# A change to a kernel

A Trainium2 kernel in raw Bass. Each change is traced through the code before it is run; then its result is given, and at the end why.

## The inputs

From the reference program:

~~~python
kernel_name = 'mk_adaln_d1_jaxref_r4_52f4b9'
_drawn_inputs = setup_inputs
def setup_inputs(seed: int=0):
    np.random.seed(seed)
    _w = jnp.asarray
    def _L0_attn_setup():
        import jax, jax.numpy as jnp
        import numpy as np
        EPS = 1e-15
        HEAD_DIM = 32
        PAD_VAL = 1.0
        key = jax.random.key(seed)
        k1, k2, k3, k4 = jax.random.split(key, 4)
        B, N, C = (2, 1024, 512)
        s = 1.0 / np.sqrt(C).astype(np.float32)
        x = jax.random.normal(k1, (B, N, C), jnp.float32)
        w_qkv = jax.random.normal(k2, (3 * C, C), jnp.float32) * s
        w_proj = jax.random.normal(k3, (C, C), jnp.float32) * s
        b_proj = jax.random.normal(k4, (C,), jnp.float32) * 0.01
        return {'x': x, 'w_qkv': w_qkv, 'w_proj': w_proj, 'b_proj': b_proj}
    _L0_attn_in = _L0_attn_setup()
    def _L0_ffn_setup():
        import jax, jax.numpy as jnp
        import numpy as np
        TOP_K = 2
        key = jax.random.key(seed)
        ks = jax.random.split(key, 4)
        G, S, F, E, H = (4, 512, 512, 8, 512)
        return {'x': jax.random.normal(ks[0], (G, S, F), dtype=jnp.float32), 'router_logits': jax.random.normal(ks[1], (F, E), dtype=jnp.float32) * 0.02, 'gating_einsum': jax.random.normal(ks[2], (E, 2, H, F), dtype=jnp.float32) * 0.02, 'linear': jax.random.normal(ks[3], (E, H, F), dtype=jnp.float32) * 0.02, 'per_expert_scale': jnp.ones((E,), dtype=jnp.float32), 'router_scale': jnp.ones((F,), dtype=jnp.float32)}
    _L0_ffn_in = _L0_ffn_setup()
    _L0_c = _w((lambda *s: np.random.randn(*s).astype(np.float32) * 0.05)(2, 512))
    _L0_wmod = _w((lambda *s: np.random.randn(*s).astype(np.float32) * 0.05)(512, 6 * 512) * 512 ** (-0.5))
    _d = {'L0_attn_x': _L0_attn_in['x'], 'L0_attn_w_qkv': _L0_attn_in['w_qkv'], 'L0_attn_w_proj': _L0_attn_in['w_proj'], 'L0_attn_b_proj': _L0_attn_in['b_proj'], 'L0_ffn_router_logits': _L0_ffn_in['router_logits'], 'L0_ffn_gating_einsum': _L0_ffn_in['gating_einsum'], 'L0_ffn_linear': _L0_ffn_in['linear'], 'L0_ffn_per_expert_scale': _L0_ffn_in['per_expert_scale'], 'L0_ffn_router_scale': _L0_ffn_in['router_scale'], 'L0_c': _L0_c, 'L0_wmod': _L0_wmod}
    _x0 = _d['L0_attn_x']
    _d['L0_attn_x'] = jax.random.normal(jax.random.fold_in(jax.random.key(seed), 1), (2, 4096, 512), dtype=_x0.dtype)
    del _x0
    return _d
def setup_inputs(seed=0):
    import zlib
    import numpy as np
    out = dict(_drawn_inputs(seed))
    spreads = {'L0_ffn_per_expert_scale': (1.0, 0.6), 'L0_ffn_router_scale': (1.0, 0.6)}
    factors = {'L0_attn_w_qkv': 8.0,
     'L0_attn_w_proj': 7.993,
     'L0_attn_b_proj': 8.0,
     'L0_ffn_router_logits': 6.807,
     'L0_ffn_gating_einsum': 5.853,
     'L0_ffn_linear': 5.858,
     'L0_c': 4.628,
     'L0_wmod': 4.646}
    for name, (base, spread) in spreads.items():
        noise = np.random.default_rng([zlib.crc32(name.encode()), seed]).standard_normal(out[name].shape)
        drawn = base * np.exp(spread * noise) if base else spread * noise
        out[name] = jnp.asarray(drawn.astype(out[name].dtype))
    for name, factor in factors.items():
        out[name] = (out[name] * factor).astype(out[name].dtype)
    return out
~~~

## The kernel

This version passes the check below. Parts that the changes do not touch are left out, as marked.

~~~python
from contextlib import ExitStack
import numpy as np
import concourse.bass as bass
from concourse import mybir
F32 = mybir.dt.float32
F32R = mybir.dt.float32r
BF16 = mybir.dt.bfloat16
I32 = mybir.dt.int32
U32 = mybir.dt.uint32
ALU = mybir.AluOpType
ACT = mybir.ActivationFunctionType
AX = mybir.AxisListType
P = 128
B, S, C = 2, 4096, 512
E, H = 8, 512
HEAD = 32
BLK = 32
NT = B * S
FC = C // P
GT = 512
TPG = GT // P
NG = NT // GT
GPB = NG // B
HG = C // P
# ... lines 25 to 36 left out
CAP = NT + P
ROW = 528
W_AT, TOK_AT = C, C + E
# ... lines 40 to 48 left out
SCAT = 16 * 2
PASSES = ((0, 0), (0, 1), (1, 0))
def at_least(eng, sem, value):
    if isinstance(value, int) and value <= 0:
        return
    eng.wait_ge(sem, value)
class Steps:
    def __init__(self, eng, sem, each):
        self.eng, self.sem, self.each = eng, sem, each
    def begin(self, turn, missing=0):
        self.base, self.n, self.at = turn * self.each - missing, 0, {}
    def did(self, ins, name=None):
        self.n += 1
        self.at[name] = self.n
        ins.then_inc(self.sem, 1)
    def after(self, name, wait=at_least):
        wait(self.eng, self.sem, self.base + self.at[name])
    def settle(self, wait=at_least):
        wait(self.eng, self.sem, self.base + self.n)
    def end(self, missing=0):
        assert self.n == self.each - missing, (self.n, self.each)
def build(nc, x, c_t, wmod, wqkv, wproj, b_proj, r_w, r_scale, pes, moe_w, out):
    qd = nc.dram_tensor("q_rows", (NG * P, FC * GT), F32, kind="Internal").ap()
    wd = nc.dram_tensor("expert_split", (E * QPE * P, 2 * QW), F32, kind="Internal").ap()
    mod_d = nc.dram_tensor("mod_rows", (B, 4 * C), F32, kind="Internal").ap()
    xs = nc.dram_tensor("expert_rows", (E * CAP + P, ROW), F32, kind="Internal").ap()
    ad = nc.dram_tensor("act_rows", (RING * P, H), F32, kind="Internal").ap()
    keep, ph1, ph2, ph3 = ExitStack(), ExitStack(), ExitStack(), ExitStack()
    def sb(stack, name, shape, dt, side=None):
        return stack.enter_context(nc.sbuf_tensor(name, shape, dt, side=side) if side else nc.sbuf_tensor(name, shape, dt))
    def sem(name):
        return keep.enter_context(nc.semaphore(name))
    bank = [keep.enter_context(nc.psum_tensor(f"bank{i}", [P, 512], F32)) for i in range(8)]
    ident = sb(keep, "ident", [P, P], F32)
    before = sb(keep, "before", [P, P], BF16)
    ones = sb(keep, "ones", [P, P], BF16)
    headmask = sb(keep, "headmask", [P, P], F32)
    iota_e = sb(keep, "iota_e", [P, E], F32)
    list_at = sb(keep, "list_at", [P, E], F32)
    lane = sb(keep, "lane", [P, 1], F32)
    item_no = sb(keep, "item_no", [P, ITEMS], F32)
# ... lines 90 to 96 stand in the diff
    ksums = sb(keep, "ksums", [P, B, FC, BLK], F32)
    rw = sb(keep, "rw", [P, FC, BLK], F32)
    rscale = sb(keep, "rscale", [P, FC], F32)
    pes_bc = sb(keep, "pes_bc", [P, E], F32)
    next_row = sb(keep, "next_row", [P, E], F32)
    tok_no = sb(keep, "tok_no", [P, TPG], F32)
    tables = sb(keep, "tables", [P, 3, ITEMS], I32)
    add_f = sb(keep, "add_f", [P, E], F32)
    padrow = sb(keep, "padrow", [P, ROW], F32)
    pad_to = sb(keep, "pad_to", [P, E], U32)
# ... lines 107 to 137 left out
    kvp = [sb(ph2, f"kvp_{k}", [P, B, FC, C], F32R) for k in ("hi", "lo")]
    def tile2(name, dt=F32R):
        return sb(ph2, name, [P, FC, GT], dt)
    on = [[tile2("on0_hi"), tile2("on0_lo")]]
    qb = [tile2(f"qb{i}", F32) for i in range(2)]
    xb = [sb(ph2, "xb0", [P, TPG, C], F32)]
    on.append([tile2("on1_hi"), tile2("on1_lo")])
    xb.append(sb(ph2, "xb1", [P, TPG, C], F32))
    den_eps = sb(ph2, "den_eps", [P, 1], F32)
    ln_eps = sb(ph2, "ln_eps", [P, 1], F32)
    part_r = sb(ph2, "part_r", [P, P], F32R)
    bias_r = sb(ph2, "bias_r", [P, B, C], F32R)
    less_sel = sb(ph2, "less_sel", [P, P], F32)
    den = sb(ph2, "den", [P, GT], F32)
    rec0 = sb(ph2, "rec0", [P, GT], F32)
    rec = sb(ph2, "rec", [P, GT], F32)
    onf = [sb(ph2, f"onf{i}", [P, GT], F32) for i in range(HG)]
# ... lines 155 to 160 stand in the diff
    lg_t = sb(ph2, "lg_t", [P, GT], F32)
    ss = sb(ph2, "ss", [P, TPG], F32)
    off_out = sb(ph2, "off_out", [P, C], F32)
    sum2, off2, mean2 = (sb(ph2, f"rows_{i}", [P, TPG], F32) for i in ("sum", "off", "mean"))
    ve2, ln2, y2, na2, rstd2 = (sb(ph2, f"ln2_{i}", [P, TPG], F32) for i in range(5))
    ve3, ln3, y3, na3, rs3 = (sb(ph2, f"rms_{i}", [P, TPG], F32) for i in range(5))
    lg, mx, dl, ex, em, wts, pos = (sb(ph2, f"route_{i}", [P, TPG, E], F32) for i in range(7))
    oh = sb(ph2, "oh", [P, 2, TPG, E], F32)
    chosen = sb(ph2, "chosen", [P, 2, TPG, E], F32)
    ix = sb(ph2, "ix", [P, TPG, E], U32)
    mkb = sb(ph2, "mkb", [P, TPG, E], BF16)
    rn, rrn = (sb(ph2, f"sum_{i}", [P, TPG], F32) for i in range(2))
    dest = [sb(ph2, f"dest{i}", [P, 2, TPG], U32) for i in range(2)]
    cnt, ntl, cend = (sb(ph2, f"cnt_{i}", [P, E], F32) for i in range(3))
    cnti = sb(ph2, "cnti", [P, E], I32)
    ntli = sb(ph2, "ntli", [P, E], I32)
    it_e, it_r, it_t, it_k = (sb(ph2, f"it_{i}", [P, ITEMS], F32) for i in range(4))
    ph2.close()
    xrow = [sb(ph3, f"xrow{i}", [P, C], F32) for i in range(DEPTH - 2)]
    x_t = [sb(ph3, f"x_t_{k}", [P, C], F32R) for k in ("hi", "lo")]
# ... lines 181 to 184 left out
    cur_tok = [sb(ph3, f"cur_tok{i}", [P, 1], U32) for i in range(DEPTH)]
# ... lines 186 to 197 left out
    Y_B, H2_B, RB_B, D_B, R_B = bank[0:2], bank[2:4], bank[4:6], bank[6], bank[7]
    M_B = [bank[0:4], [*bank[2:4], bank[7], bank[2]]]
    ALL, HALVES = slice(0, TPG), (slice(0, TPG // 2), slice(TPG // 2, TPG))
# ... lines 201 to 219 left out
    s_k, s_ke, s_klo, s_ksum1 = sem("k_done"), sem("k_taken"), sem("k_lo_ready"), sem("k_added")
    s_zhi, s_zlo, s_zk, s_zka = sem("z_hi_ready"), sem("z_lo_ready"), sem("zk_done"), sem("zk_added")
    s_vp, s_ksb, s_saks, s_hk = sem("v_proj_weights_loaded"), sem("key_sums_spread"), sem("sa_sums_ready"), sem("hk_ready")
    s_aln = sem("scalar_ln_step")
# ... lines 224 to 230 stand in the diff
    s_onhi, s_onlo, s_y, s_bias, s_x1 = sem("on_hi_ready"), sem("on_lo_ready"), sem("proj_done"), sem("bias_ready"), sem("x1_ready")
    s_step2, s_off, s_seed2, s_aln2 = sem("vector_step2"), sem("squared_offs_ready"), sem("rstd2_seed"), sem("scalar_ln2_step")
    s_h2, s_sq, s_h2t, s_h2te = sem("h2_ready"), sem("sq_ready"), sem("h2_turned"), sem("h2t_ready")
    s_lgp, s_lgt, s_lg = sem("logits_done"), sem("logits_taken"), sem("logits_turned")
    s_var3, s_seed3, s_aln3, s_ex, s_dl = sem("rms_ready"), sem("rms_seed"), sem("scalar_rms_step"), sem("exp_ready"), sem("logits_less_max")
    s_mk, s_rank, s_ranku = sem("mask_ready"), sem("rank_done"), sem("rank_taken")
    s_rowm, s_free, s_dest = sem("row_numbers"), sem("rows_cleared"), sem("dest_ready")
    s_scat = [sem(f"tile{t}_scattered") for t in range(TPG)]
# ... lines 239 to 242 left out
    s_xr = [sem(f"rows{i}_loaded") for i in range(DEPTH)]
# ... lines 244 to 248 left out
    def wait_apart(eng, sem, value):
        at_least(eng, sem, value)
        if not isinstance(value, int):
            eng.sem_inc(s_passed, 1)
    def group_rows(t, g):
        return t[bass.ds(g * GT, GT), :].rearrange("(t p) c -> p t c", p=P)
    def has(g, ahead):
        return not isinstance(g, int) or g + ahead < NG
    def run_groups1(eng, group1, between=None):
# ... lines 258 to 275 left out
    def run_groups2(eng, group2, before_last=None):
        for g in range(NG):
            if before_last and g == NG - 1:
                before_last()
            group2(g, g % 2)
    def run_items(eng, item, ring=RING):
        for i in range(1, ring + 2):
            item(i, i % ring)
        with eng.Fori(1, (ITEMS - 3) // ring) as j:
# ... lines 285 to 287 left out
            item(i, i % ring)
    def rows_back(i):
        return 16 * (NBLK + 1) * ((i // DEPTH if isinstance(i, int) else i >> 3) + 1)
# ... lines 291 to 296 stand in the diff
        eng.wait_ge(s_qst, 16 * NG)
        eng.wait_ge(s_wst, 32 * E * QPE)
        eng.wait_ge(s_gab, B)
# ... lines 300 to 306 stand in the diff
    ITEM_STEPS = 5 + E - 1 + 11
    def store_pads(eng, experts):
        for e in experts:
            r = eng.value_load(pad_to[0:1, e:e + 1], min_val=0, max_val=E * CAP)
            eng.dma_start(xs[bass.ds(r, P), :], padrow[:, :]).then_inc(s_pad, 16)
    block = keep.enter_context(nc.Block())
    @block.sync
    def _(sp):
# ... lines 315 to 329 left out
        def load_x1(g):
            sp.wait_ge(s_T, TPG * g)
            sp.wait_ge(s_zlo, TPG * g)
            sp.dma_start(xg[:, :, :], group_rows(x, g)).then_inc(s_x, 16)
# ... lines 334 to 351 left out
        def store_expert(g, s):
            sp.wait_ge(s_elo, 2 * g + s + 1)
            for k in range(2):
                sp.dma_start(wd[bass.ds((2 * g + s) * P, P), k * QW:(k + 1) * QW], f32(sp_hl[k][:, :])).then_inc(s_wst, 16)
# ... lines 356 to 362 left out
        def group1(g, par, b):
# ... lines 364 to 376 left out
            sp.dma_start(qd[bass.ds(g * P, P), :], qf[par][:, :, :].rearrange("p f t -> p (f t)")).then_inc(s_qst, 16)
        def other_weights(g):
            if g == 0:
                sp.wait_ge(s_modpe, 3)
                sp.dma_start(wv_f[:, :, :], wqkv[:, 2 * FC * C:].rearrange("p (f n) -> p f n", f=FC)).then_inc(s_vp, 16)
                sp.dma_start(wproj_f[:, :, :], wproj.rearrange("p (f n) -> p f n", f=FC)).then_inc(s_vp, 16)
        run_groups1(sp, group1, between=other_weights)
        phase1_over(sp)
        def load_q(g, par):
            wait_apart(sp, s_q2, 16 * g)
            wait_apart(sp, s_on, HG * (g - 1))
            sp.dma_start(qb[par][:, :, :].rearrange("p f t -> p (f t)"), qd[bass.ds(g * P, P), :]).then_inc(s_q2, 16)
        def load_x(g, par):
            wait_apart(sp, s_x2, 16 * g)
            sp.dma_start(xb[par][:, :, :], group_rows(x, g)).then_inc(s_x2, 16)
# ... lines 392 to 397 left out
        sp.wait_ge(s_padi, 2)
        sp.dma_start(xs[E * CAP:E * CAP + P, :], padrow[:, :]).then_inc(s_zst, 16)
        def group2(g, par):
# ... lines 401 to 408 stand in the diff
            whole, gu = 2 * QW, (FC * 2 * H) % QW
            if n in (0, 1, 4):
                q = min(n, QPE - 1)
                to = wbuf[:, bass.ds(half * 2 * EW + q * whole, whole)]
                of = wd[bass.ds((e * QPE + q) * P, P), :]
            else:
                at, width = ((0, gu), (gu, QW - gu))[n - 2]
                to = wbuf[:, bass.ds(half * 2 * EW + 2 * whole, whole)].rearrange("p (k w) -> p k w", k=2)[:, :, at:at + width]
                of = wd[bass.ds((e * QPE + 2) * P, P), :].rearrange("p (k w) -> p k w", k=2)[:, :, at:at + width]
            sp.dma_start(f32(to), of).then_inc(s_wg if n in GATE_UP else s_wd, 16)
        def early_weights():
            sp.wait_ge(s_on, HG * NG)
            sp.wait_ge(s_scat[1], SCAT * (NG - 2))
            for n in GATE_UP:
                sp.wait_ge(s_x1, TPG * (NG - 1) + n)
                load_weights(0, 0, n)
        run_groups2(sp, group2, before_last=early_weights)
# ... lines 426 to 428 left out
        def load_rows(i, at, quarters=range(NBLK)):
# ... lines 430 to 433 left out
            for b in quarters:
                sp.dma_start(xrow[at][b * BLK:(b + 1) * BLK, :].rearrange("i (a n) -> i a n", a=NBLK),
                             xs[bass.ds(r, P), b * P:(b + 1) * P].rearrange("(a i) n -> i a n", a=NBLK)).then_inc(s_xr[at], 16)
            sp.dma_start(meta[at][:, :], xs[bass.ds(r, P), W_AT:W_AT + META]).then_inc(s_xr[at], 16)
# ... lines 438 to 490 left out
    def _(pool):
        pool.memset(silu_c[:, :, :], 0.0).then_inc(s_silu0, 1)
        pool.memset(ident[:, :], 0.0).then_inc(s_id, 1)
# ... lines 494 to 513 left out
        pool.iota(tok_no[:, :], [[P, TPG]], base=0, channel_multiplier=1, allow_small_or_imprecise_dtypes=True).then_inc(s_id, 1)
# ... lines 515 to 529 left out
        def add_k(g, t):
# ... lines 531 to 534 left out
            else:
                pool.wait_ge(s_ksum1, TPG * g + t)
                pool.tensor_tensor(k_sum[:, :], k_sum[:, :], k_f[t % 2][:, :], ALU.add).then_inc(s_ksum1, 1)
# ... lines 538 to 556 left out
        def mod_rows(g):
            if g == 0:
                pool.wait_ge(s_modrow, 5)
                for k, of in enumerate((mod_held, mod_all, mod_more, mod_held)):
                    pool.dma_start(mod_d[:, k * C:(k + 1) * C], of[k * BLK:k * BLK + B, :]).then_inc(s_modst, 16)
# ... lines 562 to 565 left out
            else:
                pool.wait_ge(s_modbc, 16 * B)
# ... lines 568 to 574 left out
        for i in range(2):
            pool.memset(rows[i][:, :, C:], 0.0).then_inc(s_free, 1)
# ... lines 577 to 581 left out
        pool.tensor_scalar(padrow[:, TOK_AT:TOK_AT + 1].bitcast(I32), lane[:, :], float(NT), None, ALU.add).then_inc(s_padi, 1)
        def low_on(g, par, j):
            pool.wait_ge(s_onhi, HG * g + j + 1)
            pool.tensor_tensor(on[par][1][:, j, :], onf[j][:, :], f32(on[par][0][:, j, :]), ALU.subtract).then_inc(s_onlo, 1)
        spread_from = less_sel[:, :].rearrange("p (a n) -> p a n", n=HEAD)
        for j in range(NBLK):
            pool.wait_ge(s_sel, 3 + j)
            pool.affine_select(out=spread_from, in_=spread_from, compare_op=ALU.not_equal, fill=-1.0, base=-j * BLK,
                               pattern=[[-COPIES, P // HEAD], [0, HEAD]], channel_multiplier=1).then_inc(s_sel, 1)
# ... lines 591 to 597 stand in the diff
            pool.wait_ge(s_dest, g + 1)
            wait_apart(pool, s_rowm, 2 * g + 1)
            for t in range(TPG):
                if g == NG - 1 and t == TPG // 2:
                    pool.wait_ge(s_dest, g + 2)
# ... lines 603 to 615 stand in the diff
        phase2_over(pool)
        def item(i, at):
            pool.wait_ge(s_or, i + 1)
            wait_apart(pool, s_add, 16 * i)
            pool.indirect_dma_start(out=out, out_offset=bass.IndirectOffsetOnAxis(cur_tok[at][:, 0:1], 0), in_=orow[at % 2][:, :],
                                    in_offset=None, compute_op=ALU.add).then_inc(s_add, 16)
# ... lines 622 to 625 left out
    def _(act):
# ... lines 627 to 713 left out
        def kvp_hi(b, parts):
            for a in parts:
                act.wait_ge(s_mf, HG * b + a + 1)
# ... lines 717 to 727 left out
        def on_hi(g, par, j):
            act.wait_ge(s_on, HG * g + j + 1)
            at_least(act, s_y, TPG * (g - 1))
            act.activation(on[par][0][:, j, :], onf[j][:, :], ACT.Copy).then_inc(s_onhi, 1)
        def off_squared(g, t):
            act.wait_ge(s_x1, TPG * g + t + 1)
            at_least(act, s_off, TPG * g + t)
            act.activation(off_out[:, :], x1[:, t, :], ACT.Square, scale=-float(C), bias=sum2[:, t:t + 1],
                           accum_out=off2[:, t:t + 1]).then_inc(s_off, 1)
# ... lines 737 to 743 left out
            aln2.end()
        def square(g, t, par):
            act.wait_ge(s_h2, TPG * g + t + 1)
# ... lines 747 to 753 stand in the diff
        def logits_out(g):
            act.wait_ge(s_lgp, g + 1)
            at_least(act, s_lg, g)
            act.activation(lg_t[:, :], D_B[:, :], ACT.Copy).then_inc(s_lgt, 1)
        def logits_out_half(k):
            cols = slice(k * GT // 2, (k + 1) * GT // 2)
            act.wait_ge(s_lgp, NG + k)
# ... lines 761 to 767 left out
            aln3.end()
        def exps(g, h=ALL):
            act.wait_ge(s_dl, g + 1)
# ... lines 771 to 780 stand in the diff
            seed2(g, 0)
            if more:
                on_hi(g + 1, 1 - par, 0)
                on_hi(g + 1, 1 - par, 1)
            if before_it:
                h2t_copy(g - 1, 2)
                h2t_copy(g - 1, 3)
            if before_it and not more:
                logits_out(g - 1)
            square(g, 0, par)
            if before_it and more:
                logits_out(g - 1)
            off_squared(g, 2)
# ... lines 794 to 797 left out
            if before_it:
# ... lines 799 to 832 left out
        for b in range(NBLK // 2, NBLK):
            act.dma_start(xrow[0][b * BLK:(b + 1) * BLK, :].rearrange("i (a n) -> i a n", a=NBLK),
                          xs[bass.ds(r0, P), b * P:(b + 1) * P].rearrange("(a i) n -> i a n", a=NBLK)).then_inc(s_xr[0], 16)
# ... lines 836 to 893 left out
    def _(dve):
        tt, ts, stt = dve.tensor_tensor, dve.tensor_scalar, dve.scalar_tensor_tensor
# ... lines 896 to 904 left out
        tt(silu_c[:, :, 0:B], c_sb[:, :].rearrange("p (f b) -> p f b", b=B), c_exp[:, :].rearrange("p (f b) -> p f b", b=B), ALU.mult).then_inc(s_silu, 1)
        lns = Steps(dve, s_ln, 2 * TPG + 3)
        def stats1(g):
# ... lines 908 to 919 left out
            ts(ve[:, :], mv[:, :, 1], LN_EPS, None, ALU.add).then_inc(s_var, 1)
# ... lines 921 to 940 left out
        def low_h(g, t, par):
            dve.wait_ge(s_hhi, TPG * g + t + 1)
            dve.wait_ge(s_hf, TPG * g + t + 1)
            tt(h_t[par][1][:, :, t * P:(t + 1) * P], hf[t % 2][:, :, :], f32(h_t[par][0][:, :, t * P:(t + 1) * P]), ALU.subtract).then_inc(s_hlo, 1)
# ... lines 945 to 947 left out
        def mod_rows_of():
# ... lines 949 to 951 left out
            ts(mod_more[2 * BLK:3 * BLK, :], mod_all[2 * BLK:3 * BLK, :], 1.0, None, ALU.add).then_inc(s_modrow, 1)
# ... lines 953 to 958 left out
            stt(mod_held, mod_size, 0.25, mod_sign, ALU.max, ALU.mult).then_inc(s_modrow, 1)
        def kq_lo(f):
# ... lines 961 to 963 left out
            tt(wq[1][:, cols], raw[:, f % 2, 0:KQW], f32(wq[0][:, cols]), ALU.subtract).then_inc(s_lo, 1)
# ... lines 965 to 969 left out
        dve.tensor_copy(modcol[:, 0:FC * B], ZK_B[0][:, 0:FC * B]).then_inc(s_col, 1)
        ts(modcol[:, FC * B:], ZK_B[0][:, FC * B:2 * FC * B], 1.0, None, ALU.add).then_inc(s_col, 1)
# ... lines 972 to 992 left out
        def keep_ksums(b, cols):
            dve.wait_ge(s_ksb, b + 1)
            tt(ksums[:, b, :, :], headmask[:, 0:P:P // BLK].unsqueeze(1).to_broadcast([P, FC, BLK]),
               cols[:, 0:FC].unsqueeze(2).to_broadcast([P, FC, BLK]), ALU.mult).then_inc(s_prep, 1)
        def hk_of(b, tile):
            dve.wait_ge(s_zka, GPB * (b + 1))
            for f in range(FC):
                at = FC * B + f * B + b
                dve.wait_ge(s_saks, FC * b + f + 1)
                stt(zk[:, f, :], zk[:, f, :], modcol[:, at:at + 1], tile[:, f, :], ALU.mult, ALU.add).then_inc(s_hk, 1)
        def keep_kv(b, src):
            dve.wait_ge(s_kvt, b + 1)
            tt(kv[:, b, :].rearrange("p (a n) -> p a n", a=HG), src[:, :].rearrange("p (a n) -> p a n", a=HG),
               headmask[:, :].unsqueeze(1).to_broadcast([P, HG, P]), ALU.mult).then_inc(s_kvm, 1)
        def group1(g, par, b):
# ... lines 1008 to 1021 left out
            if not more:
                for s in range(2):
                    dve.wait_ge(s_hi, FC + 2 * g + s + 1)
                    tt(sp_hl[1][:, :], raw[:, s, :], f32(sp_hl[0][:, :]), ALU.subtract).then_inc(s_elo, 1)
# ... lines 1026 to 1035 left out
        def recip(g):
# ... lines 1037 to 1040 left out
            at_least(dve, s_rb, HG * g)
            stt(rec[:, :], den[:, :], 2.0, rec0[:, :], ALU.subtract, ALU.mult).then_inc(s_rec, 1)
            rst.end()
        def divide(g, par, j):
            dve.wait_ge(s_rb, HG * g + j + 1)
            at_least(dve, s_onlo, HG * (g - 1) + j + 1)
            tt(onf[j][:, :], RB_B[j % 2][:, :], qb[par][:, j, :], ALU.mult).then_inc(s_on, 1)
        def kvp_of(b, a):
            dve.wait_ge(s_mp, HG * b + a + 1)
            tt(kvp_f[b][a], M_B[b][a][:, :], modbc[:, b, 0, :], ALU.mult).then_inc(s_mf, 1)
        def kvp_lo(b):
            for a in range(HG):
                dve.wait_ge(s_mhi, HG * b + a + 1)
                tt(kvp[1][:, b, a, :], kvp_f[b][a], f32(kvp[0][:, b, a, :]), ALU.subtract).then_inc(s_mlo, 1)
        NORM_STEPS, ROUTE_STEPS = TPG + 2 * 5, 14
        turn = Steps(dve, s_step2, NORM_STEPS + ROUTE_STEPS)
        def per_row(ap):
            return ap.unsqueeze(2).to_broadcast([P, TPG, E])
        def per_expert(ap):
# ... lines 1060 to 1068 stand in the diff
        def mean(g, half):
            h = halves(half)
            dve.wait_ge(s_x1, TPG * g + 2 * half + 2)
            turn.did(ts(mean2[:, h], sum2[:, h], 1.0 / C, None, ALU.mult), f"mean{half}")
        def var2(g, half):
            h = halves(half)
            dve.wait_ge(s_off, TPG * g + 2 * half + 2)
            turn.did(ts(ve2[:, h], off2[:, h], float(C) ** -3, LN_EPS, ALU.mult, ALU.add), f"var{half}")
        def seed_squared(g, half):
            h = halves(half)
            dve.wait_ge(s_seed2, 2 * g + half + 1)
            turn.did(tt(na2[:, h], y2[:, h], y2[:, h], ALU.mult), f"yy{half}")
        def seed_error(half):
            h = halves(half)
            turn.after(f"yy{half}")
            turn.did(stt(na2[:, h], na2[:, h], -0.5, ve2[:, h], ALU.mult, ALU.mult), f"vyy{half}")
        def rstd2_of(half):
            h = halves(half)
            turn.after(f"vyy{half}")
            turn.did(stt(rstd2[:, h], na2[:, h], 1.5, y2[:, h], ALU.add, ALU.mult), f"rstd{half}")
        def mod_row_of(g, k):
            return modbc[:, batch_of(g), k, :]
        def centred(g, t):
            at_least(dve, s_h2, TPG * g + t - 1)
            if t % 2 == 0:
# ... lines 1094 to 1104 stand in the diff
        def rms_seed_squared(g):
            dve.wait_ge(s_seed3, g + 1)
            turn.did(tt(na3[:, :], y3[:, :], y3[:, :], ALU.mult), "yy_rms")
        def rms_seed_error():
            turn.after("yy_rms")
            turn.did(stt(na3[:, :], na3[:, :], -0.5, ve3[:, :], ALU.mult, ALU.mult), "vyy_rms")
        def rms():
            turn.after("vyy_rms")
            turn.did(stt(rs3[:, :], na3[:, :], 1.5, y3[:, :], ALU.add, ALU.mult), "rms")
        def tiles_of(h):
            return range(h.start, h.stop)
        def logits(g, h=ALL, src=R_B):
            dve.wait_ge(s_lg, g + 1)
            turn.after("rms")
            turn.did(stt(lg[:, h, :], src[:, h.start * E:h.stop * E].rearrange("p (t e) -> p t e", e=E), float(np.float32(C) ** np.float32(-0.5)),
                       rs3[:, h].unsqueeze(2).to_broadcast([P, len(tiles_of(h)), E]), ALU.mult, ALU.mult), "logits")
        def largest(h=ALL):
# ... lines 1122 to 1125 left out
        def less_max(h=ALL):
            turn.after("largest")
            tt(dl[:, h, :], lg[:, h, :], mx[:, h, 0:1].to_broadcast([P, len(tiles_of(h)), E]), ALU.subtract).then_inc(s_dl, 1)
# ... lines 1129 to 1132 left out
        def one_hot(h=ALL):
            n = len(tiles_of(h))
            turn.after("where")
            turn.did(tt(oh[:, :, h, :], iota_e[:, :].unsqueeze(1).unsqueeze(1).to_broadcast([P, 2, n, E]),
                      ix[:, h, 0:2].rearrange("p t k -> p k t").unsqueeze(3).to_broadcast([P, 2, n, E]), ALU.is_equal), "one_hot")
        def mask(h=ALL):
            turn.after("one_hot")
            tt(mkb[:, h, :], oh[:, 0, h, :], oh[:, 1, h, :], ALU.add).then_inc(s_mk, 1)
        def exp_chosen(g, h=ALL):
            dve.wait_ge(s_ex, g + 1)
            dve.wait_ge(s_mk, g + 1)
            turn.did(tt(em[:, h, :], ex[:, h, :], mkb[:, h, :], ALU.mult), "exp_chosen")
        def renorm(h=ALL):
            turn.after("exp_chosen")
            turn.did(dve.tensor_reduce(rn[:, h], em[:, h, :], AX.X, ALU.add), "renorm")
        def scaled(h=ALL):
            turn.did(tt(wts[:, h, :], em[:, h, :], pes_bc[:, :].unsqueeze(1).to_broadcast([P, len(tiles_of(h)), E]), ALU.mult), "scaled")
# ... lines 1150 to 1164 stand in the diff
                        next_row[:, :].unsqueeze(1).to_broadcast([P, len(tiles_of(h)), E]), ALU.add), "places")
        def next_places(src=R_B):
            turn.after("places")
            tt(next_row[:, :], next_row[:, :], src[:, 2 * TPG * E:2 * TPG * E + E], ALU.add).then_inc(s_ranku, 1)
        def places_chosen(h=ALL):
            turn.after("places")
            turn.did(tt(chosen[:, :, h, :], pos[:, h, :].unsqueeze(1).to_broadcast([P, 2, len(tiles_of(h)), E]), oh[:, :, h, :], ALU.mult), "chosen")
        def destinations(par, h=ALL):
            turn.after("chosen")
            with nc.allow_low_precision("row numbers under 2 ** 24, whole in both types"):
                dve.tensor_reduce(dest[par][:, :, h], chosen[:, :, h, :], AX.X, ALU.add).then_inc(s_dest, 1)
        def all_places(g, par, h=ALL, src=R_B):
            places(g, h, src)
            next_places(src)
            places_chosen(h)
            destinations(par, h)
        def choice(g, h=ALL, src=R_B):
            logits(g, h, src)
            largest(h)
            less_max(h)
            where_largest(h)
            one_hot(h)
            mask(h)
        def group2(g, par):
# ... lines 1189 to 1202 stand in the diff
            if g == 1:
                kvp_lo(1)
            if router:
                rms()
# ... lines 1207 to 1214 left out
            if not router:
                keep_kv(1, H2_B[1])
# ... lines 1217 to 1230 left out
            residual(g, 3, par)
            if not router:
# ... lines 1233 to 1241 left out
                scaled()
            var2(g, 1)
            if now:
                renorm_recip()
# ... lines 1246 to 1252 stand in the diff
                destinations(1 - par)
            rstd2_of(1)
            normed(g, 2, par)
            normed(g, 3, par)
            if not router:
                for a in range(1, HG):
                    kvp_of(1, a)
            turn.end(0 if router else ROUTE_STEPS)
        dve.wait_ge(s_free, 2)
        dve.wait_ge(s_bias, 2)
        tt(bias_r[P // 2:, :, :], gab[P // 2:, :, :], f32(bias_r[P // 2:, :, :]), ALU.subtract).then_inc(s_bias, 1)
        tt(rw[:, :, :], rw[:, :, :], rscale[:, :].unsqueeze(2).to_broadcast([P, FC, BLK]), ALU.mult).then_inc(s_prep, 1)
        for a in range(HG):
# ... lines 1266 to 1268 left out
        def low_on(j):
            dve.wait_ge(s_onhi, j + 1)
            tt(on[0][1][:, j, :], onf[j][:, :], f32(on[0][0][:, j, :]), ALU.subtract).then_inc(s_onlo, 1)
# ... lines 1272 to 1297 left out
        dve.wait_ge(s_ranku, NG + 1)
        dve.wait_ge(s_padi, 2)
        ts(pad_to[:, :], next_row[:, :], lane[:, 0:1], None, ALU.add).then_inc(s_padi, 1)
# ... lines 1301 to 1329 left out
        def x_lo(i, at):
            dve.wait_ge(s_xthi, i + 1)
            at_least(dve, s_u, i)
            tt(x_t[1][:, :], XT_B[at % 2][:, :], f32(x_t[0][:, :]), ALU.subtract).then_inc(s_xtlo, 1)
        def glu(i, at):
# ... lines 1335 to 1337 left out
            tt(hact[at % 2][:, :], U_B[:, :], gact[:, :], ALU.mult).then_inc(s_h, 1)
# ... lines 1339 to 1343 left out
        def act_lo(i):
            dve.wait_ge(s_hthi, i + 1)
            tt(act_t[1][:, :], HT_B[:, :], f32(act_t[0][:, :]), ALU.subtract).then_inc(s_htlo, 1)
# ... lines 1347 to 1354 left out
        def last_act_lo(k):
            dve.wait_ge(s_hthi, ITEMS - LAG + k + 1)
            tt(LAST_T[k][1][:, :], LAST_TURN[k][:, :], f32(LAST_T[k][0][:, :]), ALU.subtract).then_inc(s_htlo, 1)
# ... lines 1358 to 1370 left out
        def out_rows(i, at, src=O_B):
# ... lines 1372 to 1379 left out
            stt(orow[at % 2][:, :], src[:, :], cur_w[at % RING][:, 0:1], gbr[:, :], ALU.mult, ALU.mult).then_inc(s_or, 1)
# ... lines 1381 to 1412 left out
    def _(pe):
# ... lines 1414 to 1548 left out
        def denominators(g, par):
            pe.wait_ge(s_q2, 16 * (g + 1))
# ... lines 1551 to 1563 left out
        def project_sums(b, a):
            pe.wait_ge(s_kvm, b + 1)
            if b:
                pe.wait_ge(s_mf, HG * b + a // 3)
            mm(M_B[b][a][:, :], kv[:, b, a * P:(a + 1) * P], wproj_f[:, a, :], start=True, stop=True).then_inc(s_mp, 1)
        for a in range(HG):
            project_sums(0, a)
        pe.wait_ge(s_zka, NG)
        denominators(0, 0)
        pe.wait_ge(s_mf, HG)
# ... lines 1574 to 1587 left out
        def project(g, par, t, between=None):
            b = batch_of(g)
            dst = Y_B[t % 2][:, :]
            at_least(pe, s_x1, TPG * g + t - 1)
# ... lines 1592 to 1594 left out
            if t == 0:
                pe.wait_ge(s_onlo, HG * (g + 1))
            product(dst, 3, FC, lambda a, f: on[par][a][:, f, t * P:(t + 1) * P],
                    lambda k, f: kvp[k][:, b, f, :], first=False, between=between).then_inc(s_y, 1)
        def turn_h2(g, par, t):
# ... lines 1600 to 1606 stand in the diff
            if a == 0:
                pe.wait_ge(s_dene, min(g + 3, NG))
            for f in range(FC):
# ... lines 1610 to 1619 left out
        def group2(g, par):
            before_it = g > 0
            project(g, par, 0)
            if g == 1:
                pe.wait_ge(s_mf, B * HG)
# ... lines 1625 to 1659 left out
        def logits_half(k):
            h = HALVES[k]
            pe.wait_ge(s_h2te, TPG * (NG - 1) + h.stop)
            pe.wait_ge(s_dene, NG)
            pe.wait_ge(s_on, HG * NG)
# ... lines 1665 to 1667 left out
        def turn_logits_half(k):
            h = HALVES[k]
            pe.wait_ge(s_lgt, NG + k)
            pe.wait_ge(s_ranku, NG - 1)
# ... lines 1672 to 1674 left out
        def rank_half(k):
            a, b = HALVES[k].start, HALVES[k].stop
            pe.wait_ge(s_mk, NG + k)
# ... lines 1678 to 1698 left out
        def weights(e, at):
            base = pe.snap((e & 1) * (2 * EW), min_val=0, max_val=2 * EW)
            return lambda k, f: wbuf[:, bass.ds(base + (at(f) // QW * 2 * QW + k * QW + at(f) % QW), 512)]
        def gate(i, e):
# ... lines 1703 to 1705 left out
            product(G_B[:, :], 3, FC, lambda a, f: x_t[a][:, f * P:(f + 1) * P], weights(e, lambda f: f * H)).then_inc(s_g, 1)
        def up(i, e):
            at_least(pe, s_h, i)
            product(U_B[:, :], 3, FC, lambda a, f: x_t[a][:, f * P:(f + 1) * P], weights(e, lambda f: FC * H + f * H)).then_inc(s_u, 1)
        def down(i, e):
# ... lines 1711 to 1713 left out
            product(O_B[:, :], 3, H // P, lambda a, f: act_t[a][:, f * P:(f + 1) * P], weights(e, lambda f: DOWN + f * C)).then_inc(s_o, 1)
        def last_down(k, e):
# ... lines 1716 to 1724 left out
            product(LAST_O[k][:, :], 3, H // P, lambda a, f: LAST_T[k][a][:, f * P:(f + 1) * P],
                    weights(e, lambda f: DOWN + f * C)).then_inc(s_o, 1)
# ... lines 1727 to 1768 left out
~~~

## The check

Each version is built for the chip and then run in the instruction-level simulator with its race detector on. The run must end, and the outputs must be finite and agree with the reference within bounds. A version can fail by a data race, a semaphore race, a deadlock, NaN or inf, wrong values, a read of memory that it has not written, or a refusal by the build. The simulator fills memory that was never written with NaN and refuses most reads of bytes that still belong to an earlier tile.

## Change 1, to the kernel above

~~~diff
--- before.py
+++ after.py
@@ -90,7 +90,8 @@
     modcol = sb(keep, "modcol", [P, 2 * FC * B], F32)
     modbc = sb(keep, "modbc", [P, B, 4, C], F32)
     gab = sb(keep, "gab", [P, B, C], F32)
-    wproj_f = sb(keep, "wproj_f", [P, FC, C], F32)
+    rows2 = sb(keep, "rows2", [P, TPG, ROW], F32)
+    wproj_f = rows2[:, :, :].rearrange("p t r -> p (t r)")[:, 0:FC * C].rearrange("p (f n) -> p f n", f=FC)
     ones_f = sb(keep, "ones_f", [P, P], F32)
     k_sum = sb(keep, "k_sum", [P, C], F32)
     kv = sb(keep, "kv", [P, B, C], F32)
@@ -155,6 +156,7 @@
     x1 = sb(ph2, "x1", [P, TPG, C], F32)
     lnt = [sb(ph2, f"lnt{i}", [P, C], F32) for i in range(2)]
     rows = [sb(ph2, f"rows{i}", [P, TPG, ROW], F32) for i in range(2)]
+    rows.append(rows2)
     kvp_f = [[rows[b][:, t, 0:C] for t in range(TPG)] for b in range(B)]
     h2t = sb(ph2, "h2t", [P, TPG, C], F32)
     sq_out = sb(ph2, "sq_out", [P, C], F32)
@@ -224,7 +226,7 @@
     s_prep, s_kvm, s_kvt, s_mp, s_mf, s_mhi, s_mlo, s_sel = (
         sem("prep_step"), sem("kv_ready"), sem("kv_done"), sem("kvp_done"),
         sem("kvp_ready"), sem("kvp_hi_ready"), sem("kvp_lo_ready"), sem("sel_ready"))
-    s_q2, s_x2, s_x1st = sem("q_back"), sem("x_back"), sem("x1_stored")
+    s_q2, s_x2, s_x1st = sem("q_back"), sem("x_back"), [sem(f"x1_tile{t}_stored") for t in range(TPG)]
     s_den, s_aden, s_rec0, s_dene, s_rec, s_rb, s_on = (
         sem("den_done"), sem("scalar_den_step"), sem("recip_seed"), sem("den_times_seed"), sem("recip_ready"),
         sem("recip_spread"), sem("on_ready"))
@@ -291,6 +293,8 @@
     assert DEPTH == 8
     def batch_of(g):
         return g // GPB
+    def rows_of(g):
+        return rows[g % len(rows)]
     def phase1_over(eng):
         eng.wait_ge(s_zk, TPG * NG)
         eng.wait_ge(s_ksum1, TPG * NG)
@@ -300,7 +304,7 @@
     def phase2_over(eng):
         for t in range(TPG):
             eng.wait_ge(s_scat[t], SCAT * NG)
-        eng.wait_ge(s_x1st, 16 * NG)
+            eng.wait_ge(s_x1st[t], 16 * NG)
         eng.wait_ge(s_zst, 32)
         eng.wait_ge(s_it, ITEM_STEPS)
         eng.wait_ge(s_pad, 16 * E)
@@ -401,8 +405,9 @@
             more = has(g, 2)
             if more:
                 load_q(g + 2, par)
-            sp.wait_ge(s_x1, TPG * (g + 1))
-            sp.dma_start(group_rows(out, g), x1[:, :, :]).then_inc(s_x1st, 16)
+            for t in range(TPG):
+                sp.wait_ge(s_x1, TPG * g + t + 1)
+                sp.dma_start(out[g * GT + t * P:g * GT + (t + 1) * P, :], x1[:, t, :]).then_inc(s_x1st[t], 16)
             if more:
                 load_x(g + 2, par)
         def load_weights(e, half, n):
@@ -591,7 +596,7 @@
         def number_rows(g, par):
             if g:
                 wait_apart(pool, s_rowm, 2 * g)
-            pool.tensor_copy(rows[par][:, :, TOK_AT].bitcast(I32), tok_no[:, :]).then_inc(s_rowm, 1)
+            pool.tensor_copy(rows_of(g)[:, :, TOK_AT].bitcast(I32), tok_no[:, :]).then_inc(s_rowm, 1)
             wait_apart(pool, s_rowm, 2 * g + 1)
             pool.tensor_scalar(tok_no[:, :], tok_no[:, :], float(GT), None, ALU.add).then_inc(s_rowm, 1)
         def scatter(g, par):
@@ -603,13 +608,17 @@
                 wait_apart(pool, s_scat[t], SCAT * g)
                 for k in range(2):
                     pool.indirect_dma_start(out=xs, out_offset=bass.IndirectOffsetOnAxis(dest[par][:, k, t:t + 1], 0),
-                                            in_=rows[par][:, t, :], in_offset=None).then_inc(s_scat[t], 16)
+                                            in_=rows_of(g)[:, t, :], in_offset=None).then_inc(s_scat[t], 16)
         def group2(g, par):
             if has(g, 1):
                 for j in range(HG):
                     low_on(g + 1, 1 - par, j)
             if g:
                 scatter(g - 1, 1 - par)
+            if g == 1:
+                pool.wait_ge(s_mp, B * HG)
+                pool.memset(rows2[:, :, C:], 0.0).then_inc(s_free, 1)
+                pool.wait_ge(s_free, 3)
             number_rows(g, par)
         run_groups2(pool, group2)
         scatter(NG - 1, 1)
@@ -747,7 +756,7 @@
             at_least(act, s_sq, TPG * g + t)
             if t == 0:
                 at_least(act, s_var3, g)
-            act.activation(sq_out[:, :], rows[par][:, t, 0:C], ACT.Square, accum_out=ss[:, t:t + 1]).then_inc(s_sq, 1)
+            act.activation(sq_out[:, :], rows_of(g)[:, t, 0:C], ACT.Square, accum_out=ss[:, t:t + 1]).then_inc(s_sq, 1)
         def h2t_copy(g, t):
             act.wait_ge(s_h2t, TPG * g + t + 1)
             act.activation(h2t[:, t, :], H2_B[t % 2][:, :], ACT.Copy).then_inc(s_h2te, 1)
@@ -771,10 +780,9 @@
             act.activation(ex[:, h, :], dl[:, h, :], ACT.Exp).then_inc(s_ex, 1)
         def group2(g, par):
             before_it, more = g > 0, has(g, 1)
+            off_squared(g, 0)
             if before_it:
                 rms_seed(g - 1)
-            off_squared(g, 0)
-            if before_it:
                 h2t_copy(g - 1, 0)
                 h2t_copy(g - 1, 1)
             off_squared(g, 1)
@@ -1060,9 +1068,9 @@
             return ap.unsqueeze(1).to_broadcast([P, TPG, E])
         def residual(g, t, par):
             dve.wait_ge(s_y, TPG * g + t + 1)
-            dve.wait_ge(s_x2, 16 * (g + 1))
             if t == 0:
-                at_least(dve, s_x1st, 16 * g)
+                dve.wait_ge(s_x2, 16 * (g + 1))
+            at_least(dve, s_x1st[t], 16 * g)
             stt(x1[:, t, :], Y_B[t % 2][:, :], 1.0, xb[par][:, t, :], ALU.mult, ALU.add, accum_out=sum2[:, t:t + 1]).then_inc(s_x1, 1)
         def halves(half):
             return slice(2 * half, 2 * half + 2)
@@ -1094,11 +1102,13 @@
                 turn.after(f"mean{t // 2}")
             turn.did(stt(lnt[t % 2][:, :], x1[:, t, :], mean2[:, t:t + 1], mod_row_of(g, 2), ALU.subtract, ALU.mult), f"centred{t}")
         def normed(g, t, par):
-            at_least(dve, s_scat[t], SCAT * (g - 1))
+            at_least(dve, s_scat[t], SCAT * (g - len(rows) + 1))
             turn.after(f"centred{t}")
             if t % 2 == 0:
                 turn.after(f"rstd{t // 2}")
-            stt(rows[par][:, t, 0:C], lnt[t % 2][:, :], rstd2[:, t:t + 1], mod_row_of(g, 1), ALU.mult, ALU.add).then_inc(s_h2, 1)
+            if g == len(rows) - 1:
+                dve.wait_ge(s_mp, B * HG)
+            stt(rows_of(g)[:, t, 0:C], lnt[t % 2][:, :], rstd2[:, t:t + 1], mod_row_of(g, 1), ALU.mult, ALU.add).then_inc(s_h2, 1)
         def rms_var(g):
             dve.wait_ge(s_sq, TPG * (g + 1))
             ts(ve3[:, :], ss[:, :], 1.0 / C, RMS_EPS, ALU.mult, ALU.add).then_inc(s_var3, 1)
@@ -1150,15 +1160,17 @@
         def renorm_recip(h=ALL):
             turn.after("renorm")
             turn.did(dve.reciprocal(rrn[:, h], rn[:, h]), "renorm_recip")
-        def weights(par, h=ALL):
+        def weights(g, h=ALL):
             turn.after("renorm_recip")
-            turn.did(tt(rows[par][:, h, W_AT:W_AT + E], wts[:, h, :], rrn[:, h].unsqueeze(2).to_broadcast([P, len(tiles_of(h)), E]), ALU.mult), "weights")
+            if g == len(rows) - 1:
+                dve.wait_ge(s_free, 3)
+            turn.did(tt(rows_of(g)[:, h, W_AT:W_AT + E], wts[:, h, :], rrn[:, h].unsqueeze(2).to_broadcast([P, len(tiles_of(h)), E]), ALU.mult), "weights")
         def all_weights(g, par, h=ALL):
             exp_chosen(g, h)
             renorm(h)
             scaled(h)
             renorm_recip(h)
-            weights(par, h)
+            weights(min(g, NG - 1), h)
         def places(g, h=ALL, src=R_B):
             dve.wait_ge(s_rank, g + 1)
             turn.did(tt(pos[:, h, :], src[:, (TPG + h.start) * E:(TPG + h.stop) * E].rearrange("p (t e) -> p t e", e=E),
@@ -1189,14 +1201,13 @@
             router, last = g > 0, not has(g, 1)
             now = router and not last
             turn.begin(g, ROUTE_STEPS if router else 0)
+            residual(g, 0, par)
             if router:
                 rms_var(g - 1)
-            residual(g, 0, par)
-            if router:
-                rms_seed_squared(g - 1)
             if not last:
                 recip(g + 1)
             if router:
+                rms_seed_squared(g - 1)
                 rms_seed_error()
             residual(g, 1, par)
             mean(g, 0)
@@ -1246,7 +1257,7 @@
                 places_chosen()
             seed_squared(g, 1)
             if now:
-                weights(1 - par)
+                weights(g - 1)
             seed_error(1)
             if now:
                 next_places()
@@ -1600,7 +1611,7 @@
             pe.wait_ge(s_h2, TPG * g + t + 1)
             at_least(pe, s_h2te, TPG * g + t - 1)
             for f in range(FC):
-                last = pe.transpose(H2_B[t % 2][:, f * P:(f + 1) * P], rows[par][:, t, f * P:(f + 1) * P], ident[:, :])
+                last = pe.transpose(H2_B[t % 2][:, f * P:(f + 1) * P], rows_of(g)[:, t, f * P:(f + 1) * P], ident[:, :])
             last.then_inc(s_h2t, 1)
         def logits_of(g, a, b):
             pe.wait_ge(s_h2te, TPG * g + b)
~~~

### Trace

1. Hunks, in diff order.
 - `wproj_f` becomes a view of the new `rows2` (kept, [128, 4, 528] F32).
 - `rows` gains a third entry, `rows2`.
 - `s_x1st` becomes four semaphores, one per tile.
 - `rows_of(g)` = `rows[g % 3]` is added.
 - `phase2_over` waits on all four `s_x1st[t]`.
 - SP stores x1 tile by tile.
 - Pool `number_rows` and `scatter` index `rows_of(g)`; at g == 1 Pool waits `s_mp`, clears `rows2[:, :, C:]` and increments `s_free` to 3.
 - ACT `square` uses `rows_of`; `off_squared(g, 0)` moves ahead of `rms_seed(g - 1)`.
 - DVE `residual` waits `s_x2` at t == 0 only and `s_x1st[t]` per tile.
 - `normed` waits `SCAT * (g - 2)` instead of `SCAT * (g - 1)`, plus `s_mp` at g == 2.
 - `weights` takes g and waits `s_free` 3 at g == 2.
 - DVE group2 order: `residual(g, 0)` moves first and `rms_seed_squared` moves after `recip`.
 - PE `turn_h2` uses `rows_of`.

2. View and space. 4 x 528 = 2112 floats, of which `wproj_f` takes 0..2047 as [4, 512]. The flattening is contiguous, so the SP load and `wproj_f[:, a, :]` in `project_sums` address the same bytes. Growth is 64 floats, 256 bytes per partition. Three more semaphores are added; the total is not printed.

3. Can `rows2` be overwritten while `wproj_f` is still being read? Its printed reader is `project_sums`, eight matmuls counted on `s_mp`. Pool's memset waits `s_mp >= B * HG` = 8. `normed(2, t)` waits the same 8, and `number_rows(2)` follows the memset on Pool behind `s_free` 3. `kvp_of(1, a)` runs in DVE group 0, so `s_mp` reaches 8 without needing anything from Pool's group 1. The bytes are free when written, and no cycle appears.

4. Are the extra columns of `rows2` defined before the scatter of group 2? Columns 512..527 are cleared by the memset. `weights(2)` runs in DVE group 3 after `s_free` 3, and `number_rows(2)` writes column 520. The earlier `dve.wait_ge(s_free, 2)` cannot be met by the third increment alone, since that one follows both earlier memsets on Pool.

5. Ring of three. `normed(g, t)` overwrites rows used by group g-3. Scatter adds 32 = SCAT per group and tile, so `SCAT * (g - 2)` covers groups 0..g-3. At g = 3 it waits 32, group 0. At g = 15 it waits 32*13, groups 0..12; rows[0] was last used by group 12. `number_rows(g)` follows `scatter(g-1)`, whose waits cover groups through g-2. The tail's `weights(min(g, NG - 1), h)` uses rows[0], as `scatter(15)` does. The row bytes are covered.

6. x1 per tile. The store of tile t of group g waits `s_x1 >= 4g+t+1`; `residual(g+1, t)` waits `s_x1st[t] >= 16(g+1)`. Each semaphore thus has one store in flight. `load_x(g+2)` still follows `s_x1 >= 4g+4` through t = 3. The DRAM slice matches the old "(t p)" layout.

7. Could the reordering deadlock? `residual(g, 0)` needs `project(g, 0)`, which needs `low_on(g)` from Pool's group g-1 start. ACT's `rms_seed(g-1)` yields `s_seed3`, read by `rms_seed_squared`, which already followed `residual(g, 0)`. `off2` and `sum2` from group g-1 are consumed before `residual(g, 0)`, since `var2(g-1, 1)` waited on `s_off`. Nothing printed closes a cycle.

8. What else did the old `SCAT * (g - 1)` wait protect? Scatter has a second operand in SBUF: `IndirectOffsetOnAxis(dest[par][:, k, t:t + 1], 0)`. `dest` still has two entries. `destinations` for group q writes `dest[q % 2]`, last read by `scatter(q-2)`. Its printed wait is only `turn.after("chosen")`. Under the old code `normed(q, t)`, earlier on DVE, waited `SCAT * (q - 1)`, groups 0..q-2, for every tile. That closed the write-after-read. Now `normed(q, t)` covers only 0..q-3.

9. Middle trip, q = 6, written in DVE group 7 into `dest[0]`, against `scatter(4)`. `normed(7, 2)` and `normed(7, 3)` wait SCAT*5, which covers group 4, but they come after `destinations(1 - par)`. The earlier `normed(6, 2)` and `(6, 3)` cover only groups 0..3. Tiles 2 and 3 of `scatter(4)` therefore have no completion wait on DVE. There is one indirect path: `residual(7, t)` needs `s_y`, which needs `low_on(7)`, issued by Pool after `scatter(4)`. That shows the scatters were issued, not that they completed. The Trainium skill's DMA page gives the completion semaphore as the ordering available; its SWDGE section has the Q7 cores building descriptors, but does not say when an indirect transfer finishes with its offsets. If offsets were finished at issue, this trip would be covered.

10. Last trip, q = 15, written by DVE's tail into `dest[1]`, against `scatter(13)`. `normed(15, t)` waits SCAT*13, groups 0..12. `scatter(13)` is issued in Pool's group2(14), after `low_on(15)`, the last `low_on`; group 15 has none as `has(15, 1)` is false. Even issue of `scatter(13)` is thus not shown to DVE by any printed wait. SP's `s_scat[1] >= SCAT * (NG - 2)` is on SP and covers one tile; SP's later stores do not gate DVE before these destinations. Pool's own waits in `scatter(14)` order Pool, not DVE. Some DVE tail lines are left out.

11. Does another printed semaphore pass from Pool to DVE late enough? `s_free` 3 dates from group 1, the printed `s_padi` increment on Pool from set-up, and `s_rowm` is waited on by Pool only. `s_dest` runs from DVE to Pool. None closes the gap.

12. Weighing. The row ring, the alias, the x1 stores and the new order are all closed by printed lines. The relaxed `normed` wait also removed the order between a scatter reading its `dest` entries and DVE rewriting that buffer two groups later. It is weakest at the last group, where neither issue nor completion is shown. The forecast is a data race on `dest`; values may well come out right in time order, but nothing printed orders the two accesses. The left-out tail lines are the remaining doubt.

Verdict before the run: it fails with a data race (chance of passing: 27 in 100).

### Result

The version failed with a data race.

~~~text
RaceCondition: Single-core race (core 0)
WRITE(dest0) without proper synchronization with prior op READ(dest0) that updates tile2_scattered to 16, but this WRITE only waited on tile2_scattered >= 0.
Prior Instruction I-13413 :  PL DMACopy out=[dt.float32@expert_rows_set:[[528, 66688], [1, 528]]] in=[dt.float32@rows0_set+1056:[[2112, 128], [1, 528]], dt.uint32@dest0_set+2:[[8, 128], [1, 1]], R[Pool_last_index_13411]] queue=qPoolDynamic mode=Copy oob_is_err=True cce_op=AluOpType.bypass single_packet=False ant_dge_precooked=False  update:S[tile2_scattered]+=16
Current Instruction I-18029 : DVE TensorReduce wait:S[vector_step2]>=94 out=[dt.uint32@dest0_set:[[8, 128], [1, 8]]] in=[dt.float32@chosen_set:[[64, 128], [8, 8], [1, 8]]] op=AluOpType.add axis=AxisListType.X  update:S[dest_ready]++1
~~~

## Trying a fix

Step 8 found it: `dest0` is rewritten by `destinations` for group 2 while `scatter(0)`'s read, counted to 16 on `tile2_scattered`, has met only a wait for 0. The repair waits in `places`, which knows its group and precedes `destinations`, in `group2` and the tail alike.

~~~diff
--- before.py
+++ after.py
@@ -1173,4 +1173,6 @@
             weights(min(g, NG - 1), h)
         def places(g, h=ALL, src=R_B):
+            for t in range(TPG):
+                at_least(dve, s_scat[t], SCAT * (min(g, NG - 1) - 1))
             dve.wait_ge(s_rank, g + 1)
             turn.did(tt(pos[:, h, :], src[:, (TPG + h.start) * E:(TPG + h.stop) * E].rearrange("p (t e) -> p t e", e=E),
~~~

For group 2 the wait is 32 on all four tiles, both scatters of group 0; for group 15 it is 448, groups 0 to 13. The cap by `NG - 1` keeps the tail's second half from waiting on its own group. `scatter(q - 2)` is issued before Pool reaches `low_on(q + 1)`, so no cycle is expected. The row ring stays at three. The doubt left is a later fault, likely in unprinted lines or the shifted phase 3 layout. Chance of passing: 77 in 100.

The patched version passed the check.

The run confirms that the waits in `places` close the reported race; the patched version was not run on a chip. The patch cures the reuse, but holds `places` for all four tiles, earlier than the reduce needs; `destinations` would do. That `places` runs in `group2` and the tail was a guess at left-out lines. Uncapped, NG would wait for 480, groups 0 to 14, not "its own group". For q = 15 no `low_on(q + 1)` exists.

## Why change 1 failed

The rule, from the message, is that a write to `dest0` needs a wait showing that the indirect DMA which read it has completed. Before the change `normed(2, 2)`, earlier on DVE than the reduce, waited for 32 through `SCAT * (g - 1)`.

Harm on a chip is unclear: `low_on(3)` follows `scatter(0)` on Pool and precedes `residual(3, t)`, but that shows issue, and neither the printed lines nor the message tells when the offsets are read. At q = 15 the printed lines do not show even the issue of `scatter(13)`.

The trace in hindsight. Step 8 decided it and holds: `dest` "still has two entries" while the relaxed `normed` wait covers groups 0..q-3. The message confirms the pair and a tile that step 9 named, tile 2, and settles that its indirect `low_on` path does not satisfy the checker. It came at q = 2 against `scatter(0)`, a trip the trace did not follow; q = 6 and q = 15 lack the same wait, and the failing run reported neither. Step 10 rested partly on the left-out DVE tail. The patched version passed over all groups. Neither result settles when the offsets are read on a chip.

To carry over. When a wait is relaxed because one ring grows, list every other buffer that the old wait protected, here the scatter's offset tile as well as its rows, and recount each one's ring from the first reuse.
